# A change to a kernel

A Trainium2 kernel in raw Bass. Each change is traced through the code before it is run; then its result is given, and at the end why.

## The inputs

From the reference program:

~~~python
kernel_name = 'mk_decoder_postln_d1_seqx_r2_1d0daa'
~~~

The reference program's inputs, by name, type and shape:

~~~text
x: float32 [8, 224, 512]
ctx_768: float32 [8, 750, 384]
L0_attn_norm_w: float32 [512]
L0_attn_Wq: float32 [512, 1024]
L0_attn_Wkv: float32 [512, 2048]
L0_attn_Wo: float32 [1024, 512]
L0_attn_q_gamma: float32 [16, 64]
L0_attn_k_gamma: float32 [16, 64]
L0_xattn_Wq: float32 [512, 1024]
L0_xattn_Wk: float32 [384, 1024]
L0_xattn_Wv: float32 [384, 1024]
L0_xattn_Wo: float32 [1024, 512]
L0_xattn_bo: float32 [512]
L0_ffn_w_gate: float32 [2048, 512]
L0_ffn_w_up: float32 [2048, 512]
L0_ffn_w_down: float32 [512, 2048]
~~~

## The kernel

This version passes the check below. Parts that the changes do not touch are left out, as marked.

~~~python
from contextlib import ExitStack
import concourse.bass as bass
from concourse import mybir
ALU = mybir.AluOpType
ACT = mybir.ActivationFunctionType
AX = mybir.AxisListType
F32 = mybir.dt.float32
F32R = mybir.dt.float32r
I32 = mybir.dt.int32
BF16 = mybir.dt.bfloat16
P = 128
BANK = 512
# ... lines 13 to 18 left out
RSQRT_LINKS = 11
# ... lines 20 to 26 left out
class Chain:
    def __init__(self, eng, sem, per_step):
        self.eng, self.sem, self.per, self.n = eng, sem, per_step, 0
    def step(self, at):
        self.at, self.n = at, 0
    def link(self, ins):
        self.n += 1
        ins.then_inc(self.sem, 1)
        self.eng.wait_ge(self.sem, self.at(self.per, self.n))
    def end(self):
        assert self.n == self.per, (self.n, self.per)
def counter(b, g, steps):
    return lambda per, k: b * per + (g * steps * per + k)
# ... lines 40 to 46 left out
def self_attention(nc, x, norm_w, Wq, Wkv, Wo, q_gamma, k_gamma, acc, x1):
    B, N, DM = x.shape
    H, D = q_gamma.shape
    HG = H // GROUPS
    NP = HG // 2
    GC = HG * D
    KC = DM // P
    R = N // 2
    VP = 3 * D
    assert GC == BANK and D == HALF and R <= P
    with ExitStack() as ctx:
        def sb(name, shape, dt=F32):
            return ctx.enter_context(nc.sbuf_tensor("sa_" + name, shape, dt))
        def sem(name):
            return ctx.enter_context(nc.semaphore("sa_" + name))
# ... lines 62 to 64 left out
        stage = sb("stage", [P, 2, KC, GC])
        w_hi = sb("w_hi", [P, 4, KC, GC], F32R)
        w_lo = sb("w_lo", [P, 4, KC, GC], F32R)
        wnorm = sb("wnorm", [R, DM])
        gam = sb("gam", [P, 2, H])
        xin = sb("xin", [R, 2, DM])
        res = sb("res", [R, 2, DM])
# ... lines 72 to 79 left out
        xt_hi = sb("xt_hi", [P, KC, N], F32R)
        xt_lo = sb("xt_lo", [P, KC, N], F32R)
# ... lines 82 to 112 left out
        def pair_view(t, c):
            v = t[:, c, :, :]
            return bass.AP(t, v.offset, [v.ap[0], (VP, NP), (2 * D, 2), (1, D)])
# ... lines 116 to 123 left out
        w_in = [sem("w_in0"), sem("w_in1")]
        w_hi_done = sem("w_hi_done")
        w_done = sem("w_done")
        x_in = sem("x_in")
        res_in = sem("res_in")
# ... lines 129 to 146 left out
        own = sem("own")
# ... lines 148 to 158 left out
        def _(sp):
            sp.dma_start(wnorm[:, :], norm_w.unsqueeze(0).to_broadcast([R, DM])).then_inc(consts, 16)
            for half in range(2):
                for t, gamma in enumerate((q_gamma, k_gamma)):
                    sp.dma_start(gam[HALF * half:HALF * half + D, t, :],
                                 gamma.rearrange("h d -> d h"),
                                 allow_slow_non_contiguous=True).then_inc(consts, 16)
            for g in range(GROUPS):
                c0 = g * GC
                blocks = [Wq[:, c0:c0 + GC], Wkv[:, c0:c0 + GC], Wkv[:, H * D + c0:H * D + c0 + GC], Wo[c0:c0 + GC, :]]
                for i, w in enumerate(blocks):
                    n = 4 * g + i
                    if n >= 2:
                        sp.wait_ge(w_done, n - 1)
                    sp.dma_start(stage[:, n % 2], w.rearrange("(k p) n -> p k n", p=P)).then_inc(w_in[n % 2], 16)
                if g:
                    sp.wait_ge(y_free, B + 1)
                with sp.Fori(0, B) as b:
                    at = counter(b, g, B)
                    sp.wait_ge(xn_done, at(2, 1))
                    sp.dma_start(xin[:, :, :], x[b].rearrange("(c r) n -> r c n", r=R)).then_inc(x_in, 16)
                    sp.wait_ge(drained[slot["Y1"]], step_before("Y1", at))
                    src = acc if g else x
                    sp.dma_start(res[:, :, :], src[b].rearrange("(c r) n -> r c n", r=R)).then_inc(res_in, 16)
        @block.gpsimd
        def _(pool):
# ... lines 185 to 190 left out
            for g in range(GROUPS):
                with pool.Fori(0, B) as b:
                    at = counter(b, g, B)
                    for p in range(NP):
# ... lines 195 to 197 left out
                        pool.tensor_tensor(o_hi[:, p, :], o32[:, p % 2, :], zeros[:, :], ALU.add).then_inc(o_hi_done, 1)
# ... lines 199 to 210 left out
        def _(pe):
# ... lines 212 to 223 left out
            def project(at):
                for t in range(2):
                    pe.wait_ge(drained[slot[f"XT{t}"]], drained_count(f"XT{t}", at))
                for c in range(2):
                    for i, t in enumerate("QKV"):
                        u = f"{t}{c}"
                        pe.wait_ge(drained[slot[u]], free_count(u, at))
                        passes = [(xs, ws, k) for k in range(KC) for xs, ws in ((xt_hi, w_hi), (xt_hi, w_lo), (xt_lo, w_hi))]
# ... lines 232 to 249 left out
            def scores(h, at):
                u = f"S{h}"
                pe.wait_ge(drained[slot[u]], free_count(u, at))
                for t in "QK":
                    pe.wait_ge(drained[slot[f"T{t}{h // 2}"]], drained_count(f"T{t}{h // 2}", at))
# ... lines 255 to 285 left out
            for g in range(GROUPS):
                pe.wait_ge(w_done, 4 * (g + 1))
                with pe.Fori(0, B) as b:
# ... lines 289 to 303 left out
        def _(act):
            def row_squares(at):
                act.wait_ge(x_in, at(16, 16))
                for c in range(2):
                    act.activation(sq[:, c, :], xin[:, c, :], ACT.Square, accum_out=ss[:, c:c + 1]).then_inc(ss_done, 1)
# ... lines 309 to 348 left out
            for g in range(GROUPS):
                if g:
                    act.wait_ge(filled[slot["Y1"]], plan.uses[slot["Y1"]] * g * B)
                for i in range(4):
                    n = 4 * g + i
                    act.wait_ge(w_in[n % 2], 16 * (n // 2 + 1))
                    act.activation(w_hi[:, i], stage[:, n % 2], ACT.Copy).then_inc(w_hi_done, 1)
                with act.Fori(0, B) as b:
# ... lines 357 to 383 left out
        def _(dve):
            chain = Chain(dve, own, 3 * (1 + RSQRT_LINKS) + NP)
            ln_chain = Chain(dve, ln_own, 4 + RSQRT_LINKS)
            def norm_rows(at):
                dve.wait_ge(ss_done, at(2, 2))
                chain.link(dve.tensor_scalar(ms[:, :], ss[:, :], 1.0 / DM, RMS_EPS, ALU.mult, ALU.add))
                rsqrt(dve, chain, ms[:, :], rstd[:, :], newton[:, 0:2])
                for c in range(2):
                    dve.scalar_tensor_tensor(xn[:, c, :], xin[:, c, :], rstd[:, c:c + 1], wnorm[:, :],
                                             ALU.mult, ALU.mult).then_inc(xn_done, 1)
            def norm_heads(c, at):
                for i in range(2):
                    dve.wait_ge(sq_done, at(4, 2 * c + i + 1))
                    dve.tensor_reduce(ssq[:, i, :], sq[:, i, :].rearrange("r (h d) -> r h d", d=D), AX.X, ALU.add).then_inc(sq_used, 1)
                dve.wait_ge(sq_used, at(4, 2 * c + 2))
                sums_q = ssq[:, :, :].rearrange("r t h -> r (t h)")
                chain.link(dve.tensor_scalar(sums_q, sums_q, 1e-24, None, ALU.max))
                rsqrt(dve, chain, sums_q, rq[:, :, :].rearrange("r t h -> r (t h)"), newton[:, :])
                rows = ps(f"Q{c}")[0:R, :].rearrange("r (h d) -> r h d", d=D)
                dve.tensor_tensor(qr[:, c, :, :, :], rows.unsqueeze(2).to_broadcast([R, HG, 2, D]),
                                  rq[:, 0, :].unsqueeze(2).unsqueeze(3).to_broadcast([R, HG, 2, D]),
                                  ALU.mult).then_inc(drained[slot[f"Q{c}"]], 1)
                rows = ps(f"K{c}")[0:R, :].rearrange("r (h d) -> r h d", d=D)
                dve.tensor_tensor(kr[:, c, :].rearrange("r (h d) -> r h d", d=D), rows,
                                  rq[:, 1, :].unsqueeze(2).to_broadcast([R, HG, D]), ALU.mult).then_inc(drained[slot[f"K{c}"]], 1)
            def split_qk(p, at):
                u = f"TQ{p}"
                dve.wait_ge(t_hi_done, at(2 * HG, 4 * p + 2))
                for h in (2 * p, 2 * p + 1):
                    lo = dve.scalar_tensor_tensor(q_lo[:, h, :], ps(u)[:, (h % 2) * N:(h % 2) * N + N],
# ... lines 414 to 416 left out
                for h in (2 * p, 2 * p + 1):
                    p0 = HALF * (h % 2)
                    dve.wait_ge(t_hi_done, at(2 * HG, 4 * p + h % 2 + 3))
                    lo = dve.scalar_tensor_tensor(k_st[HALF - p0:P - p0, h, :], ps(u)[p0:p0 + HALF, 0:N],
# ... lines 421 to 426 left out
            def normalise(p, at):
# ... lines 428 to 431 left out
                chain.link(dve.reciprocal(sums[:, p % 2, :], sums[:, p % 2, :]))
# ... lines 433 to 435 left out
            def finish(at):
                dve.wait_ge(res_in, at(16, 16))
                dve.wait_ge(y_free, at(1, 1))
                for c in range(2):
                    u = f"Y{c}"
                    dve.wait_ge(filled[slot[u]], filled_count(u, at))
                    dve.tensor_tensor(y[:, c, :], ps(u)[0:R, :], res[:, c, :], ALU.add).then_inc(drained[slot[u]], 1)
                if g:
                    for c in range(2):
                        dve.wait_ge(drained[slot[f"Y{c}"]], drained_count(f"Y{c}", at))
                    layernorm(dve, ln_chain, [y[:, 0, :], y[:, 1, :]], stats, mv, rs[:, :], newton[:, 0:2], y_done)
# ... lines 447 to 449 left out
            dve.tensor_scalar(gam[:, :, :], gam[:, :, :], 1.0, float(D) ** 0.5, ALU.add, ALU.mult).then_inc(gam_ready, 1)
            dve.wait_ge(gam_ready, 1)
            for g in range(GROUPS):
# ... lines 453 to 456 left out
                with dve.Fori(0, B) as b:
                    at = counter(b, g, B)
                    chain.step(at)
                    ln_chain.step(counter(b, 0, B))
# ... lines 461 to 484 left out
                    finish(at)
                    chain.end()
                    if g:
                        ln_chain.end()
def cross_attention(nc, x1, ctx, Wq, Wk, Wv, Wo, bo, acc, x2):
    B, N, DM = x1.shape
    _, S, CD = ctx.shape
    H = Wq.shape[1] // HALF
    D = HALF
    HG = H // GROUPS
    NP = HG // 2
    GC = HG * D
    KC, CC = DM // P, CD // P
    R = N // 2
# ... lines 499 to 506 left out
    with ExitStack() as ctx_mem:
        def sb(name, shape, dt=F32):
            return ctx_mem.enter_context(nc.sbuf_tensor("ca_" + name, shape, dt))
        def sem(name):
            return ctx_mem.enter_context(nc.semaphore("ca_" + name))
# ... lines 512 to 516 left out
        stage = sb("stage", [P, KC, GC])
        blocks_k = [KC, CC, CC, KC]
# ... lines 519 to 521 left out
        xin = sb("xin", [R, 2, DM])
        res = sb("res", [R, 2, DM])
        y = sb("y", [R, 2, DM])
        xt_hi = sb("xt_hi", [P, KC, N], F32R)
        xt_lo = sb("xt_lo", [P, KC, N], F32R)
# ... lines 527 to 550 left out
        order += [(f"V{j}", f"T{j % 3}") for j in range(JC)]
        for h in range(HG):
            order += [(f"S{h}.{c}", ("SA", "SB")[c]) for c in range(2)]
            order += [(f"T{h}.{u}", f"T{u}") for u in range(3)]
# ... lines 555 to 564 left out
        w_in = sem("w_in")
        w_hi_done = sem("w_hi_done")
        w_done = sem("w_done")
        x_in = sem("x_in")
        ctx_landed = sem("ctx_landed")
        res_in = sem("res_in")
# ... lines 571 to 584 left out
        own = sem("own")
        HI = {}
        n_hi = 0
        for u, n in [("Q", 4)] + [(f"K{p}", 2) for p in range(NP)] \
                + [(f"V{j}", 1) for j in range(JC)] + [(f"T{h}.{t}", 1) for h in range(HG) for t in range(3)]:
# ... lines 590 to 602 left out
        def two_halves(u, p0, n):
            v = ps(u)[p0:p0 + n, :]
            return bass.AP(ps(u), v.offset, [v.ap[0], (BANK + S // 2 - S1, 2), (1, S // 2)])
        def v_view(j, lo):
            v = v_st[:, j, :, :]
            first, step = (D, D) if lo else (0, 3 * D)
            return bass.AP(v_st, v.offset + first, [v.ap[0], (4 * D, NP), (step, 2), (1, D)])
# ... lines 610 to 612 left out
        def _(sp):
            sp.dma_start(bias[:, :], bo.unsqueeze(0).to_broadcast([R, DM])).then_inc(consts, 16)
            for g in range(GROUPS):
                c0 = g * GC
                for i, w in enumerate((Wq[:, c0:c0 + GC], Wk[:, c0:c0 + GC], Wv[:, c0:c0 + GC], Wo[c0:c0 + GC, :])):
                    if 4 * g + i:
                        sp.wait_ge(w_done, 4 * g + i)
                    sp.dma_start(stage[:, 0:blocks_k[i], :], w.rearrange("(k p) n -> p k n", p=P)).then_inc(w_in, 16)
                if g:
                    sp.wait_ge(y_free, B + 1)
                with sp.Fori(0, B) as b:
                    at = counter(b, g, B)
                    sp.wait_ge(xt_hi_done, at(1, 1))
                    sp.dma_start(xin[:, :, :], x1[b].rearrange("(c r) n -> r c n", r=R)).then_inc(x_in, 16)
                    main = ctx[b, 0:J * (JC - 1), :].rearrange("(j p) n -> p j n", p=J)
                    sp.wait_ge(ct_hi_done, at(2 * CC, 1))
                    sp.dma_start(ctx_in[:, 0:JC - 1, :], main).then_inc(ctx_landed, 16)
                    sp.dma_start(ctx_in[0:JL, JC - 1, :], ctx[b, J * (JC - 1):S, :]).then_inc(ctx_landed, 16)
                    sp.wait_ge(drained[slot["Y1"]], step_before("Y1", at))
                    src = acc if g else x1
                    sp.dma_start(res[:, :, :], src[b].rearrange("(c r) n -> r c n", r=R)).then_inc(res_in, 16)
        @block.gpsimd
        def _(pool):
# ... lines 636 to 639 left out
            for g in range(GROUPS):
                with pool.Fori(0, B) as b:
                    at = counter(b, g, B)
                    for p in range(NP):
# ... lines 644 to 647 left out
                        pool.tensor_tensor(o_hi[:, p, :], o32[:, p % 2, :], zeros[:, :], ALU.add).then_inc(o_hi_done, 1)
# ... lines 649 to 651 left out
                    dst = x2 if g else acc
# ... lines 653 to 657 left out
        def _(pe):
            pe.wait_ge(made, 2)
            def transposes(at):
                pe.wait_ge(x_in, at(16, 16))
                pe.wait_ge(drained[slot["XT"]], free_count("XT", at))
                for k in range(KC):
                    for c in range(2):
                        col = BANK * (k // 2) + (k % 2) * N + c * R
                        mm = pe.transpose(ps("XT")[:, col:col + R], xin[:, c, k * P:k * P + P], ident[0:R, 0:R])
# ... lines 667 to 678 left out
            def project_q(at):
                pe.wait_ge(drained[slot["XT"]], drained_count("XT", at))
                pe.wait_ge(drained[slot["Q"]], free_count("Q", at))
                for p in range(NP):
                    col = BANK * (p // 2) + (p % 2) * N
                    todo = passes(KC, w_hi[0], w_lo[0], xt_hi, xt_lo)
# ... lines 685 to 688 left out
            def project_k(p, at):
# ... lines 690 to 694 left out
                for half in range(2):
                    for n, (k, ws, cs) in enumerate(todo):
                        mm = pe.matmul(ps(u)[:, BANK * half:BANK * half + SH], ws[:, k, p * P:p * P + P],
                                       cs[:, k, half * S1:half * S1 + SH], start=(n == 0), stop=(n == len(todo) - 1))
# ... lines 699 to 707 left out
            def scores(h, c, at):
# ... lines 709 to 712 left out
                for half in range(2):
                    for n, qs in enumerate((q_hi, q_lo)):
                        mm = pe.matmul(ps(u)[0:R, BANK * half:BANK * half + SH], qs[:, h, c * R:c * R + R],
                                       k_st[:, h, half * S1:half * S1 + SH], start=(n == 0), stop=(n == 1))
                mm.then_inc(filled[slot[u]], 1)
            def transpose_weights(h, t, at):
                u = f"T{h}.{t}"
# ... lines 720 to 728 left out
            def values(h, at):
                u = f"O{h}"
                pe.wait_ge(drained[slot[u]], free_count(u, at))
                for j in range(JC):
                    if j % 2 == 0:
                        pe.wait_ge(drained[slot[f"T{h}.{j // 2}"]], drained_count(f"T{h}.{j // 2}", at))
# ... lines 735 to 748 left out
            for g in range(GROUPS):
                pe.wait_ge(w_done, 4 * (g + 1))
                with pe.Fori(0, B) as b:
# ... lines 752 to 771 left out
        def _(act):
            def hi_parts(at):
# ... lines 774 to 776 left out
                for k in range(CC):
                    u = f"CT{k}"
                    act.wait_ge(filled[slot[u]], filled_count(u, at))
                    for half in range(2):
                        j0, j1 = 3 * J * half, (3 * J, S)[half]
                        act.activation(ct_hi[:, k, j0:j1], ps(u)[:, BANK * half:BANK * half + j1 - j0], ACT.Copy).then_inc(ct_hi_done, 1)
                act.wait_ge(filled[slot["Q"]], filled_count("Q", at))
                for odd in range(2):
                    src = ps("Q")[HALF * odd:HALF * odd + HALF, :].rearrange("p (a m) -> p a m", a=2)[:, :, 0:2 * N]
                    src = src.rearrange("p a (c i) -> p a c i", c=2)
                    for half in range(2):
                        act.activation(both_halves(q_hi, HALF * half, odd), src, ACT.Copy).then_inc(hi_done, 1)
# ... lines 789 to 799 left out
            def exponentials(h, c, at):
                u = f"S{h}.{c}"
                act.wait_ge(max_done, at(2 * HG, 2 * h + c + 1))
                act.activation(pr[:, h % 2, c, :].rearrange("r (a s) -> r a s", a=2), two_halves(u, 0, R), ACT.Exp,
                               bias=nmax[:, h % 2, c:c + 1], accum_out=wsum[:, h % 2, c:c + 1]).then_inc(drained[slot[u]], 1)
# ... lines 805 to 807 left out
            def weights_hi(h, t, at):
                u = f"T{h}.{t}"
# ... lines 810 to 819 left out
            for g in range(GROUPS):
                if g:
                    act.wait_ge(filled[slot["Y1"]], plan.uses[slot["Y1"]] * g * B)
                for i in range(4):
                    act.wait_ge(w_in, 16 * (4 * g + i + 1))
                    act.activation(w_hi[i][:, :, :], stage[:, 0:blocks_k[i], :], ACT.Copy,
                                   scale=float(D) ** -0.5 if i == 0 else 1.0).then_inc(w_hi_done, 1)
                with act.Fori(0, B) as b:
# ... lines 828 to 844 left out
        def _(dve):
            ln_chain = Chain(dve, own, 4 + RSQRT_LINKS)
            def lo_parts(at):
# ... lines 848 to 851 left out
                for k in range(CC):
                    u = f"CT{k}"
                    for half in range(2):
                        dve.wait_ge(ct_hi_done, at(2 * CC, 2 * k + half + 2))
                        j0, j1 = 3 * J * half, (3 * J, S)[half]
                        lo = dve.tensor_tensor(ct_lo[:, k, j0:j1], ps(u)[:, BANK * half:BANK * half + j1 - j0],
                                               f32(ct_hi[:, k, j0:j1]), ALU.subtract)
                    lo.then_inc(drained[slot[u]], 1)
                for odd in range(2):
# ... lines 861 to 864 left out
                    for half in range(2):
                        lo = dve.tensor_tensor(both_halves(q_lo, HALF * half, odd), src, f32(both_halves(q_hi, p0, odd)), ALU.subtract)
                lo.then_inc(drained[slot["Q"]], 1)
                for p in range(NP):
                    u = f"K{p}"
                    for odd in range(2):
                        p0 = HALF * odd
                        dve.wait_ge(hi_done, hi_count(u, 1 - odd, at))
                        lo = dve.tensor_tensor(k_st[HALF - p0:P - p0, 2 * p + odd, :].rearrange("p (a s) -> p a s", a=2),
# ... lines 874 to 881 left out
            def maxima(h, c, at):
# ... lines 883 to 885 left out
                dve.tensor_reduce(nmax[:, h % 2, c:c + 1], both, AX.XY, ALU.max, negate=True).then_inc(max_done, 1)
# ... lines 887 to 892 left out
            def weights_lo(h, t, at):
                u = f"T{h}.{t}"
# ... lines 895 to 897 left out
            def add_values(h, at):
# ... lines 899 to 901 left out
                if p >= 2 and h % 2 == 0:
                    dve.wait_ge(o_split, at(NP, p - 1))
                dve.tensor_tensor(o32[p0:p0 + HALF, p % 2, :], ps(u)[p0:p0 + HALF, 0:N], tmp[p0:p0 + HALF, h % 2, :],
                                  ALU.add).then_inc(drained[slot[u]], 1)
            def finish(at):
                dve.wait_ge(res_in, at(16, 16))
                dve.wait_ge(y_free, at(1, 1))
                for c in range(2):
                    u = f"Y{c}"
                    dve.wait_ge(filled[slot[u]], filled_count(u, at))
                    dve.tensor_tensor(y[:, c, :], ps(u)[0:R, 0:DM], res[:, c, :], ALU.add).then_inc(drained[slot[u]], 1)
                    dve.wait_ge(drained[slot[u]], drained_count(u, at))
                    if not g:
                        dve.tensor_tensor(y[:, c, :], y[:, c, :], bias[:, :], ALU.add).then_inc(y_done, 1)
                if g:
                    layernorm(dve, ln_chain, [y[:, 0, :], y[:, 1, :]], stats, mv, rs[:, :], newton[:, :], y_done)
            for used in drained.values():
                dve.sem_inc(used, 1)
            dve.wait_ge(consts, 16)
            for g in range(GROUPS):
                for i in range(4):
                    dve.wait_ge(w_hi_done, 4 * g + i + 1)
                    dve.scalar_tensor_tensor(w_lo[i][:, :, :], stage[:, 0:blocks_k[i], :], float(D) ** -0.5 if i == 0 else 1.0,
                                             f32(w_hi[i][:, :, :]), ALU.mult, ALU.subtract).then_inc(w_done, 1)
                with dve.Fori(0, B) as b:
                    at = counter(b, g, B)
                    ln_chain.step(counter(b, 0, B))
                    lo_parts(at)
                    maxima(0, 0, at)
                    maxima(0, 1, at)
                    for h in range(HG):
                        normalise(h, at)
                        if h + 1 < HG:
                            maxima(h + 1, 0, at)
                            maxima(h + 1, 1, at)
                        for t in range(3):
                            weights_lo(h, t, at)
                        if h:
                            add_values(h - 1, at)
                    add_values(HG - 1, at)
                    finish(at)
                    if g:
                        ln_chain.end()
def rsqrt(dve, chain, x, y, t):
    chain.link(dve.tensor_scalar(t.bitcast(I32), x.bitcast(I32), 1, None, ALU.logical_shift_right))
    chain.link(dve.tensor_scalar(y.bitcast(I32), t.bitcast(I32), -1.0, RSQRT_GUESS, ALU.mult, ALU.add))
    for _ in range(3):
        chain.link(dve.tensor_tensor(t, x, y, ALU.mult))
        chain.link(dve.scalar_tensor_tensor(t, t, -0.5, y, ALU.mult, ALU.mult))
        chain.link(dve.scalar_tensor_tensor(y, t, 1.5, y, ALU.add, ALU.mult))
def layernorm(dve, chain, rows, stats, mv, rs, t, done):
    for c, r in enumerate(rows):
        chain.link(dve.bn_stats(stats[:, c, :], r))
    dve.memset(rs, 0.0)
    for c in range(len(rows)):
        last = dve.bn_aggr(mv[:, c, :], stats[:, c, :])
    chain.link(last)
    chain.link(dve.tensor_scalar(mv[:, :, 1], mv[:, :, 1], LN_EPS, None, ALU.add))
    rsqrt(dve, chain, mv[:, :, 1], rs, t)
    for c, r in enumerate(rows):
        dve.tensor_scalar(r, r, mv[:, c, 0:1], rs[:, c:c + 1], ALU.subtract, ALU.mult).then_inc(done, 1)
def feed_forward(nc, x2, w_gate, w_up, w_down, out):
    M, DM = x2.shape
    F = w_gate.shape[0]
    KC, FC, FB = DM // P, F // P, F // BANK
    T = M // P
    OC = DM // P
    assert M % P == 0 and DM == BANK and FB == 4 and KC == 4
    with ExitStack() as ctx:
        def sb(name, shape, dt=F32):
            return ctx.enter_context(nc.sbuf_tensor("ff_" + name, shape, dt))
        def sem(name):
            return ctx.enter_context(nc.semaphore("ff_" + name))
        gu_ps = [ctx.enter_context(nc.psum_tensor(f"ff_gu{i}", [P, BANK], F32)) for i in range(4)]
        xt_ps = ctx.enter_context(nc.psum_tensor("ff_xt_ps", [P, BANK], BF16))
        ht_ps = [ctx.enter_context(nc.psum_tensor(f"ff_ht_ps{i}", [P, BANK], BF16)) for i in range(2)]
        y_ps = ctx.enter_context(nc.psum_tensor("ff_y_ps", [P, BANK], F32))
        ident = sb("ident", [P, P])
        ident_b = sb("ident_b", [P, P], BF16)
        ones = sb("ones", [P, P])
# ... lines 982 to 988 stand in the diff
        res = sb("res", [P, DM])
        amax = sb("amax", [P, 1])
        xscale = sb("xscale", [P, 1])
        x_unit = sb("x_unit", [P, 2])
        xr = sb("xr", [P, DM])
        xq = sb("xq", [P, DM], BF16)
        xqt = sb("xqt", [P, KC, P], BF16)
        sg = sb("sg", [P, 2, BANK])
        h = sb("h", [P, F])
        hmax = sb("hmax", [P, 1])
        hscale = sb("hscale", [P, 1])
        h_unit = sb("h_unit", [P, 2])
        hq = sb("hq", [P, F], BF16)
        hqt = sb("hqt", [P, FC, P], BF16)
        y = sb("y", [P, DM])
        stats = sb("stats", [P, 1, 6])
        mv = sb("mv", [P, 1, 2])
# ... lines 1006 to 1012 stand in the diff
        wt_filled = [sem("wt_filled0"), sem("wt_filled1")]
        wt_copied = sem("wt_copied")
        x_in = sem("x_in")
        res_in = sem("res_in")
        xq_done = sem("xq_done")
        xt_filled = sem("xt_filled")
        xqt_done = sem("xqt_done")
        gate_filled = sem("gate_filled")
        up_filled = sem("up_filled")
        sg_done = sem("sg_done")
        h_done = sem("h_done")
        hq_done = sem("hq_done")
        ht_filled = sem("ht_filled")
        hqt_done = sem("hqt_done")
        y_filled = sem("y_filled")
        y_summed = sem("y_summed")
        y_done = sem("y_done")
        stored = sem("stored")
        y_free = sem("y_free")
        own = sem("own")
        prep = sem("prep")
        w_src = [w_gate.rearrange("(t p) i -> p t i", p=P), w_up.rearrange("(t p) i -> p t i", p=P),
                 w_down.rearrange("(t p) i -> p t i", p=P)]
        blocks_of = [(FC, KC), (FC, KC), (OC, FC)]
        block = ctx.enter_context(nc.Block())
        @block.sync
        def _(sp):
# ... lines 1040 to 1051 stand in the diff
            pool.sem_inc(y_free, 1)
            pool.memset(ones[:, :], 1.0).then_inc(made, 1)
            pool.wait_ge(made, 3)
            pool.tensor_copy(ident_b[:, :], ident[:, :]).then_inc(made, 1)
            with pool.Fori(0, T) as t:
                pool.wait_ge(y_done, t + 1)
                pool.dma_start(out[bass.ts(t, P), :], y[:, :]).then_inc(stored, 16)
                pool.wait_ge(stored, 16 * t + 16)
                pool.sem_inc(y_free, 1)
            pool.wait_ge(stored, 16 * T)
        @block.tensor
        def _(pe):
            pe.sem_inc(y_filled, 1)
# ... lines 1065 to 1072 stand in the diff
                    for r0 in range(0, rows, 4):
                        if n >= 2:
                            pe.wait_ge(wt_copied, n - 1)
                        for r in range(r0, r0 + 4):
                            at = (r * cols + k) * P
                            mm = pe.transpose(ht_ps[n % 2][:, (r - r0) * P:(r - r0) * P + P], tern[:, m % 2, at:at + P], ident_b[:, :])
                        mm.then_inc(wt_filled[n % 2], 1)
                        n += 1
            pe.wait_ge(wt_copied, n)
            def transpose_x(t):
                pe.wait_ge(xq_done, t + 2)
                pe.wait_ge(xqt_done, t)
                for k in range(KC):
                    mm = pe.transpose(xt_ps[:, k * P:k * P + P], xq[:, k * P:k * P + P], ident_b[:, :])
                mm.then_inc(xt_filled, 1)
            def gate_up(t, first):
                pe.wait_ge(xqt_done, t + 1)
                for f in range(FB):
                    for m, (done, used) in enumerate(((gate_filled, sg_done), (up_filled, h_done))):
                        if not first or f >= 2:
                            pe.wait_ge(used, FB * t + f - 1)
                        for k in range(KC):
                            mm = pe.matmul(gu_ps[(2 * f + m) % 4][:, :], xqt[:, k, :], wt[m][:, k * F + f * BANK:k * F + f * BANK + BANK],
                                           start=(k == 0), stop=(k == KC - 1))
                        mm.then_inc(done, 1)
            def transpose_h(t, first):
                pe.wait_ge(hq_done, t + 1)
                for q in range(FB):
                    if not first or q >= 2:
                        pe.wait_ge(hqt_done, FB * t + q - 1)
                    for j in range(4 * q, 4 * q + 4):
                        mm = pe.transpose(ht_ps[q % 2][:, (j % 4) * P:(j % 4) * P + P], hq[:, j * P:j * P + P], ident_b[:, :])
                    mm.then_inc(ht_filled, 1)
            def down(t):
                pe.wait_ge(hqt_done, FB * t + FB)
                pe.wait_ge(y_summed, t + 1)
                for k in range(FC):
                    mm = pe.matmul(y_ps[:, :], hqt[:, k, :], wt[2][:, k * DM:k * DM + DM], start=(k == 0), stop=(k == FC - 1))
                mm.then_inc(y_filled, 1)
            transpose_x(0)
            gate_up(0, True)
            transpose_x(1)
            gate_up(1, False)
            transpose_h(0, True)
            down(0)
            with pe.Fori(2, T) as t:
                transpose_x(t)
                gate_up(t, False)
                transpose_h(t - 1, False)
                down(t - 1)
            transpose_h(T - 1, False)
# ... lines 1124 to 1131 stand in the diff
                        act.wait_ge(wt_filled[n % 2], n // 2 + 1)
                        at = (k * rows + r0) * P
                        act.activation(wt[m][:, at:at + BANK], ht_ps[n % 2][:, :], ACT.Copy).then_inc(wt_copied, 1)
                        n += 1
            def copy_x(t):
                act.wait_ge(xt_filled, t + 1)
                act.wait_ge(up_filled, FB * t)
                act.activation(xqt[:, :, :], xt_ps[:, :].rearrange("p (k n) -> p k n", k=KC), ACT.Copy).then_inc(xqt_done, 1)
            def silu(t, first):
                for f in range(FB):
                    act.wait_ge(gate_filled, FB * t + f + 1)
                    if not first or f >= 2:
                        act.wait_ge(h_done, FB * t + f - 1)
                    act.activation(sg[:, f % 2, :], gu_ps[(2 * f) % 4][:, :], ACT.Silu, scale=x_unit[:, 0:1]).then_inc(sg_done, 1)
            def copy_h(t):
                for q in range(FB):
                    act.wait_ge(ht_filled, FB * t + q + 1)
                    if q == 0:
                        act.wait_ge(y_filled, t + 1)
                    act.activation(hqt[:, 4 * q:4 * q + 4, :], ht_ps[q % 2][:, :].rearrange("p (k n) -> p k n", k=4),
                                   ACT.Copy).then_inc(hqt_done, 1)
            copy_x(0)
            silu(0, True)
            with act.Fori(1, T) as t:
                copy_x(t)
                silu(t, False)
                copy_h(t - 1)
            copy_h(T - 1)
        @block.vector
        def _(dve):
            for used in (xq_done, y_summed):
                dve.sem_inc(used, 1)
            prepared = Chain(dve, prep, 4)
# ... lines 1165 to 1172 stand in the diff
                prepared.link(dve.tensor_scalar(w, w, wscale[:, m:m + 1], 1.0, ALU.mult, ALU.min))
                prepared.link(dve.tensor_scalar(w, w, -1.0, ROUND, ALU.max, ALU.add))
# ... lines 1175 to 1182 stand in the diff
                chain.link(dve.tensor_scalar(amax[:, :], amax[:, :], 1e-5, None, ALU.max))
                dve.tensor_scalar(x_unit[:, :], wmean[:, 0:2], amax[:, 0:1], 1.0 / 127.0, ALU.mult, ALU.mult)
                chain.link(dve.reciprocal(xscale[:, :], amax[:, :]))
# ... lines 1186 to 1192 stand in the diff
                    dve.scalar_tensor_tensor(h[:, f * BANK:f * BANK + BANK], gu_ps[(2 * f + 1) % 4][:, :], x_unit[:, 1:2],
                                             sg[:, f % 2, :], ALU.mult, ALU.mult).then_inc(h_done, 1)
            def quantise_h(t):
                dve.wait_ge(h_done, FB * t + FB)
                dve.tensor_copy(h_unit[:, 1:2], h_unit[:, 0:1])
                chain.link(dve.tensor_reduce(hmax[:, :], h[:, :], AX.X, ALU.max, apply_absolute_value=True))
                chain.link(dve.tensor_scalar(hmax[:, :], hmax[:, :], 1e-5, None, ALU.max))
                dve.tensor_scalar(h_unit[:, 0:1], wmean[:, 2:3], hmax[:, 0:1], 1.0 / 127.0, ALU.mult, ALU.mult)
                chain.link(dve.reciprocal(hscale[:, :], hmax[:, :]))
                chain.link(dve.tensor_scalar(hscale[:, :], hscale[:, :], 127.0, None, ALU.mult))
                chain.link(dve.tensor_scalar(h[:, :], h[:, :], hscale[:, 0:1], ROUND, ALU.mult, ALU.add))
                dve.wait_ge(ht_filled, FB * t)
                dve.tensor_scalar(hq[:, :], h[:, :], -ROUND, None, ALU.add).then_inc(hq_done, 1)
            def finish(t, unit):
                dve.wait_ge(res_in, 16 * t + 16)
                dve.wait_ge(y_filled, t + 2)
                dve.wait_ge(y_free, t + 1)
                dve.scalar_tensor_tensor(y[:, :], y_ps[:, :], h_unit[:, unit:unit + 1], res[:, :], ALU.mult, ALU.add).then_inc(y_summed, 1)
                dve.wait_ge(y_summed, t + 2)
                layernorm(dve, chain, [y[:, :]], stats, mv, rs[:, 0:1], newton[:, 0:1], y_done)
            dve.memset(h_unit[:, :], 0.0).then_inc(prep, 1)
# ... lines 1214 to 1229 stand in the diff
        return nc.dram_tensor(name, x.shape, F32, kind="Internal").ap()
    acc1, x1, acc2, x2 = rows("acc1"), rows("x1"), rows("acc2"), rows("x2")
    self_attention(nc, x, norm_w, Wq, Wkv, Wo, q_gamma, k_gamma, acc1, x1)
    cross_attention(nc, x1, ctx_768, xWq, xWk, xWv, xWo, bo, acc2, x2)
    feed_forward(nc, x2.rearrange("b n d -> (b n) d"), w_gate, w_up, w_down, out.rearrange("b n d -> (b n) d"))
_INS = ["x", "ctx_768", "L0_attn_norm_w", "L0_attn_Wq", "L0_attn_Wkv", "L0_attn_Wo", "L0_attn_q_gamma", "L0_attn_k_gamma",
        "L0_xattn_Wq", "L0_xattn_Wk", "L0_xattn_Wv", "L0_xattn_Wo", "L0_xattn_bo", "L0_ffn_w_gate", "L0_ffn_w_up", "L0_ffn_w_down"]
def kernel(**inputs):
    import numpy as _np
    import concourse.bacc as _bacc
    from concourse import mybir as _mybir
    from concourse.bass_utils import run_bass_kernel_spmd as _run
    nc = _bacc.Bacc("TRN2", target_bir_lowering=False, num_devices=1)
    arrays, args = {}, []
    for name in _INS:
        a = _np.ascontiguousarray(inputs[name])
        arrays[f"in_{name}_dram"] = a
        args.append(nc.dram_tensor(f"in_{name}_dram", a.shape, _mybir.dt.from_np(a.dtype), kind="ExternalInput").ap())
    shape = inputs["x"].shape
    args.append(nc.dram_tensor("out_dram", shape, _mybir.dt.float32, kind="ExternalOutput").ap())
    decoder_layer(nc, *args)
    r = _run(nc, [arrays], core_ids=[0])
    return r.results[0]["out_dram"]
~~~

## The check

Each version is built for the chip and then run in the instruction-level simulator with its race detector on. The run must end, and the outputs must be finite and agree with the reference within bounds. A version can fail by a data race, a semaphore race, a deadlock, NaN or inf, wrong values, a read of memory that it has not written, or a refusal by the build. The simulator fills memory that was never written with NaN and refuses most reads of bytes that still belong to an earlier tile.

## Change 1, to the kernel above

~~~diff
--- before.py
+++ after.py
@@ -982,7 +982,8 @@
         raw = sb("raw", [P, 2, KC * F])
         tern = sb("tern", [P, 2, KC * F], BF16)
         wt = [sb(f"wt{m}", [P, KC * F], BF16) for m in range(3)]
-        part = sb("part", [P, 3])
+        part = sb("part", [P, 3, 2])
+        mag = sb("mag", [P, KC * F // 2], BF16)
         wmean = sb("wmean", [P, 3])
         wscale = sb("wscale", [P, 3])
         xin = sb("xin", [P, DM])
@@ -1006,7 +1007,7 @@
         rs = sb("rs", [P, 1])
         newton = sb("newton", [P, 1])
         made = sem("made")
-        w_in = [sem("w_in0"), sem("w_in1")]
+        w_in = [[sem(f"w_in{i}_{half}") for half in range(2)] for i in range(2)]
         part_done = sem("part_done")
         total_done = sem("total_done")
         tern_done = sem("tern_done")
@@ -1040,12 +1041,19 @@
             for m in range(3):
                 if m >= 2:
                     sp.wait_ge(tern_done, m - 1)
-                sp.dma_start(raw[:, m % 2, :].rearrange("p (t i) -> p t i", t=blocks_of[m][0]), w_src[m]).then_inc(w_in[m % 2], 16)
-            with sp.Fori(0, T) as t:
-                sp.wait_ge(xq_done, t + 1)
-                sp.dma_start(xin[:, :], x2[bass.ts(t, P), :]).then_inc(x_in, 16)
+                rows = blocks_of[m][0]
+                w = raw[:, m % 2, :].rearrange("p (t i) -> p t i", t=rows)
+                for half in range(2):
+                    of = slice(half * rows // 2, (half + 1) * rows // 2)
+                    sp.dma_start(w[:, of, :], w_src[m][:, of, :]).then_inc(w_in[m % 2][half], 16)
+            sp.dma_start(xin[:, :], x2[0:P, :]).then_inc(x_in, 16)
+            with sp.Fori(0, T - 1) as t:
+                sp.wait_ge(xq_done, t + 2)
+                sp.dma_start(xin[:, :], x2[bass.ds(t * P + P, P), :]).then_inc(x_in, 16)
                 sp.wait_ge(y_summed, t + 1)
                 sp.dma_start(res[:, :], x2[bass.ts(t, P), :]).then_inc(res_in, 16)
+            sp.wait_ge(y_summed, T)
+            sp.dma_start(res[:, :], x2[M - P:M, :]).then_inc(res_in, 16)
         @block.gpsimd
         def _(pool):
             make_identity(pool, ident, made)
@@ -1065,8 +1073,10 @@
             pe.wait_ge(made, 4)
             n = 0
             for m in range(3):
-                pe.wait_ge(part_done, m + 1)
-                pe.matmul(y_ps[:, m:m + 1], ones[:, :], part[:, m:m + 1], start=True, stop=True).then_inc(total_done, 1)
+                pe.wait_ge(part_done, 2 * m + 2)
+                for half in range(2):
+                    mm = pe.matmul(y_ps[:, m:m + 1], ones[:, :], part[:, m, half:half + 1], start=(half == 0), stop=(half == 1))
+                mm.then_inc(total_done, 1)
                 pe.wait_ge(tern_done, m + 1)
                 rows, cols = blocks_of[m]
                 for k in range(cols):
@@ -1124,8 +1134,19 @@
             down(T - 1)
         @block.scalar
         def _(act):
+            def magnitudes(m):
+                for half in range(2):
+                    act.wait_ge(w_in[m % 2][half], 16 * (m // 2 + 1))
+                    if m or half:
+                        act.wait_ge(part_done, 2 * m + half)
+                    c0 = half * KC * F // 2
+                    act.activation(mag[:, :], raw[:, m % 2, c0:c0 + KC * F // 2], ACT.Abs,
+                                   accum_out=part[:, m, half:half + 1]).then_inc(part_done, 1)
             n = 0
+            magnitudes(0)
             for m in range(3):
+                if m + 1 < 3:
+                    magnitudes(m + 1)
                 rows, cols = blocks_of[m]
                 for k in range(cols):
                     for r0 in range(0, rows, 4):
@@ -1165,8 +1186,6 @@
             for m in range(3):
                 prepared.step(lambda per, k: per * m + k)
                 w = raw[:, m % 2, :]
-                dve.wait_ge(w_in[m % 2], 16 * (m // 2 + 1))
-                dve.tensor_reduce(part[:, m:m + 1], w, AX.X, ALU.add, apply_absolute_value=True).then_inc(part_done, 1)
                 dve.wait_ge(total_done, m + 1)
                 prepared.link(dve.tensor_scalar(wmean[:, m:m + 1], y_ps[:, m:m + 1], 1.0 / (DM * F), 1e-5, ALU.mult, ALU.max))
                 prepared.link(dve.reciprocal(wscale[:, m:m + 1], wmean[:, m:m + 1]))
@@ -1175,8 +1194,9 @@
                 if m >= 2:
                     dve.wait_ge(wt_copied, FC * KC // 4 * (m - 1))
                 dve.tensor_scalar(tern[:, m % 2, :], w, -ROUND, None, ALU.add).then_inc(tern_done, 1)
+            X = 5
             LN = 3 + RSQRT_LINKS
-            chain = Chain(dve, own, 5 + 5 + LN)
+            chain = Chain(dve, own, X + 5 + LN)
             def quantise_x(t):
                 dve.wait_ge(x_in, 16 * t + 16)
                 chain.link(dve.tensor_reduce(amax[:, :], xin[:, :], AX.X, ALU.max, apply_absolute_value=True))
@@ -1186,7 +1206,9 @@
                 chain.link(dve.tensor_scalar(xscale[:, :], xscale[:, :], 127.0, None, ALU.mult))
                 chain.link(dve.tensor_scalar(xr[:, :], xin[:, :], xscale[:, 0:1], ROUND, ALU.mult, ALU.add))
                 dve.tensor_scalar(xq[:, :], xr[:, :], -ROUND, None, ALU.add).then_inc(xq_done, 1)
-            def hidden(t):
+            def hidden(t, first):
+                if not first:
+                    dve.wait_ge(hq_done, t)
                 for f in range(FB):
                     dve.wait_ge(sg_done, FB * t + f + 1)
                     dve.wait_ge(up_filled, FB * t + f + 1)
@@ -1214,16 +1236,20 @@
             dve.wait_ge(prep, 3 * 4 + 1)
             chain.step(lambda per, k: k)
             quantise_x(0)
-            hidden(0)
+            hidden(0, True)
+            quantise_x(1)
             quantise_h(0)
-            with dve.Fori(1, T) as t:
-                chain.step(lambda per, k: t * per - LN + k)
-                quantise_x(t)
-                hidden(t)
+            with dve.Fori(1, T - 1) as t:
+                chain.step(lambda per, k: t * per + X - LN + k)
+                hidden(t, False)
+                quantise_x(t + 1)
                 quantise_h(t)
                 finish(t - 1, 1)
                 chain.end()
-            chain.step(lambda per, k: T * per - LN + k)
+            chain.step(lambda per, k: (T - 1) * per + X - LN + k)
+            hidden(T - 1, False)
+            quantise_h(T - 1)
+            finish(T - 2, 1)
             finish(T - 1, 0)
 def decoder_layer(nc, x, ctx_768, norm_w, Wq, Wkv, Wo, q_gamma, k_gamma, xWq, xWk, xWv, xWo, bo, w_gate, w_up, w_down, out):
     def rows(name):
~~~

### Trace

1. Hunks in order.
 - `part` becomes [P, 3, 2]; `mag` [P, 4096] BF16 is new.
 - `w_in` becomes four semaphores, by slot and half.
 - The sync queue loads each weight in two halves and x tile 0 unconditionally. Its loop runs T-1 trips, loading x tile t+1 and `res` tile t; `res` T-1 follows the loop.
 - The tensor queue waits `part_done` 2m+2 and sums two columns into `y_ps[:, m:m+1]`.
 - The scalar queue gains `magnitudes(m)`.
 - The vector queue loses the weight reduce and its `w_in` wait. `hidden` gains an `hq_done` wait.
 - `quantise_x(t + 1)` now sits between `hidden(t)` and `quantise_h(t)`, and the `chain` bases change.

2. Space. The asserts give DM=512 and F=2048, so KC=4 and FC=16. In bytes per partition: raw 65536, tern 32768, wt 49152 and mag 8192 make 155648. The identities and ones add 1280; xin, res, xr and y add 8192; xq and xqt 2048; sg 4096; h 8192; hq and hqt 8192. That is 187648 plus small tiles, well below the roughly 208 KiB in the Trainium skill's SBUF page. It fits.

3. Halves. For m=0, rows=16 gives slices 0:8 and 8:16 of 512 columns, so 4096 each. For m=2, rows=4 gives 0:2 and 2:4 of 2048, again 4096. `c0` = 0 or 4096 matches both, so each half's semaphore covers exactly the bytes its `ACT.Abs` reads.

4. Can two DMAs fill one `w_in` semaphore? Only m=0 and m=2 share a slot. m=2 waits `tern_done` 1, which follows `total_done` 1, then `part_done` 2, then both waits at 16. The waits for m=2 are 16*(2//2+1)=32. The two transfers never overlap on one semaphore, and the same path orders m=2's write of `raw[:, 0]` behind every reader.

5. `mag` and `part`. `mag` is rewritten by each of six activations. Waits before them are none, 1, 2, 3, 4, 5, each equal to the number of activations already issued, so each earlier write has completed. The six `part` columns are distinct. Is the accumulator started afresh each time? The passing `row_squares` writes `ss` with `accum_out` every trip, and no printed line clears it. The ScalarE tables page in the Trainium skill says fp32 results are added, so the BF16 `mag` does not round the sum. Operands are SBUF fp32 in, SBUF BF16 out and an fp32 accumulator.

6. DVE lost its `w_in` wait; may it touch `raw` too early? `dve.wait_ge(total_done, m + 1)` precedes its first use. The increment is on the second matmul, after `pe.wait_ge(part_done, 2 * m + 2)`, and those increments follow ACT's waits on both halves. The in-place scaling is therefore behind both the load and the Abs reads.

7. `y_ps`. `start` at half 0 and plain accumulation at half 1 form one group, with no other group between. Its clearing of the bank's bits leaves earlier columns' data. DVE reads column m before `tern_done` m+1, and PE waits for that before matmul m+1, so there is no bank collision. Two [P,1] columns summed against `ones` give the old total.

8. Preparation deadlock? ACT runs mag(0), mag(1), copies of m=0, mag(2), copies of m=1, copies of m=2. mag(1) needs only unconditional loads. mag(2) needs `tern_done` 1, which needs only mag(0). DVE's third ternary needs `wt_copied` 16, which is the copies of m=0. PE's m=1 total needs `part_done` 4, given before those copies. No cycle appears. `prepared` keeps four links a trip, so 3*4+1 still holds after the memset.

9. Input loads. `xq_done` starts at 1. Trip 0 waits 2 (quantise 0 done), loads x1, waits `y_summed` 1, loads res0. Trip 1 waits 3, loads x2, waits 2 (finish 0), loads res1. Trip T-2 waits T, loads x T-1, waits T-1, loads res T-2. The tail waits T and loads res T-1. `t * P + P` peaks at (T-1)*P, in bounds. Each new load follows the previous tile's consumption, so neither `x_in` nor `res_in` has two transfers in flight.

10. Cycle between sync and vector? The vector order is qx0, hid0, qx1, qh0, then hid1, qx2, qh1, fin0, then hid2, qx3, qh2, fin1. x3 sits behind res1, which needs fin0; fin0 precedes qx3. In general x tile t+1 needs fin(t-2), always earlier on DVE than qx(t+1). That closes.

11. Cycle with tensor and scalar? PE trip t runs transpose_x(t), gate_up(t), transpose_h(t-1), down(t-1). `hidden(t)` needs gate_up(t), which needs qx(t) and h_done through hidden(t) in step. qx(t+1) needs nothing from PE. qh(t) waits `ht_filled` 4t, from transpose_h(t-1), which needs `hq_done` t from the previous DVE trip and ACT's copies. fin(t-1) needs down(t-1), which needs `y_summed` t, from fin(t-2). In the tail, qh(T-1) needs transpose_h(T-2), fin(T-2) needs down(T-2), and down(T-1) needs `y_summed` T from fin(T-2). All close.

12. Does qx(t+1) overwrite `xq` under transpose_x(t)? hidden(t) has waited `up_filled` 4t+4, whose matmuls follow `xqt_done` t+1 and hence `xt_filled` t+1. Safe.

13. Does qx(t+1) overwrite `x_unit` early? ACT's last reader silu(t) is covered by `sg_done` 4t+4 in hidden(t). DVE's own reader is the last op of hidden(t), with no `h_done` wait between now. Two linked operations, the reduce and the max, complete before the `x_unit` write. The PSUM page of the Trainium skill calls the VectorE queue strict FIFO, and here the sequencer waits on completions of later instructions. A read followed by two completed later operations is finished. In the other direction, three links follow the `x_unit` write before hidden(t+1), and `xq_done` leads ACT to it.

14. `h`. hidden(t) overwrites `h`, last read by the unlinked `hq` write of qh(t-1). `dve.wait_ge(hq_done, t)` equals exactly t quantisations (no initial increment), so it covers that read. The first call skips it rightly.

15. `own` counts. LN=14, per=24. Before the loop: 5+5+5=15. Base at t=1: 24+5-14=15. A trip has 5+5+14=24 and `end` agrees. After T-2 trips: 15+24(T-2)=24T-33; the tail base is 24(T-1)-9=24T-33. No wait is loose or unreachable.

16. `h_unit`. qh(t) moves column 0 to column 1, then writes t's unit; fin(t-1, 1) reads t-1's unit. The tail's qh(T-1), fin(T-2, 1), fin(T-1, 0) keep this pairing. The copy's old reader is behind the `y_summed` wait in `finish`.

17. Weighing. No fault was found. The riskiest new access is the `x_unit` rewrite directly after `hidden(t)`; it is closed by `chain.link(dve.tensor_scalar(amax[:, :], amax[:, :], 1e-5, None, ALU.max))` together with the `sg_done` waits. A residual doubt is the builder's view of a BF16 output beside an fp32 accumulator. The forecast is a pass.

Verdict before the run: it passes the check (chance of passing: 88 in 100).

### Result

The version passed the check.

## Why change 1 passed

A near version failed with a data race:

~~~text
RaceCondition: Single-core race (core 0)
WRITE(ff_h) without proper synchronization with prior op READ(ff_h) which is DVE instruction #3371, but this WRITE is only synchronized with DVE instructions through #3370.
Prior Instruction I-5975 : DVE TensorScalarPtr wait:S[ff_ht_filled]>=0 out=[dt.bfloat16@ff_hq_set:[[2048, 128], [1, 2048]]] in=[dt.float32@ff_h_set:[[2048, 128], [1, 2048]], -12582912] op0=AluOpType.add reverse0=False op1=AluOpType.bypass reverse1=False apply_transpose=False is_tensor_scalar_addr=False is_scalar_tensor_tensor=False is_tensor_tensor_scan=False negate_second_output=False  update:S[ff_hq_done]++1
[cut]
~~~

From that version to this one:

~~~diff
--- before.py
+++ after.py
@@ -1047,9 +1047,12 @@
                     of = slice(half * rows // 2, (half + 1) * rows // 2)
                     sp.dma_start(w[:, of, :], w_src[m][:, of, :]).then_inc(w_in[m % 2][half], 16)
-            with sp.Fori(0, T) as t:
-                sp.wait_ge(xq_done, t + 1)
-                sp.dma_start(xin[:, :], x2[bass.ts(t, P), :]).then_inc(x_in, 16)
+            sp.dma_start(xin[:, :], x2[0:P, :]).then_inc(x_in, 16)
+            with sp.Fori(0, T - 1) as t:
+                sp.wait_ge(xq_done, t + 2)
+                sp.dma_start(xin[:, :], x2[bass.ds(t * P + P, P), :]).then_inc(x_in, 16)
                 sp.wait_ge(y_summed, t + 1)
                 sp.dma_start(res[:, :], x2[bass.ts(t, P), :]).then_inc(res_in, 16)
+            sp.wait_ge(y_summed, T)
+            sp.dma_start(res[:, :], x2[M - P:M, :]).then_inc(res_in, 16)
         @block.gpsimd
         def _(pool):
@@ -1204,5 +1207,7 @@
                 chain.link(dve.tensor_scalar(xr[:, :], xin[:, :], xscale[:, 0:1], ROUND, ALU.mult, ALU.add))
                 dve.tensor_scalar(xq[:, :], xr[:, :], -ROUND, None, ALU.add).then_inc(xq_done, 1)
-            def hidden(t):
+            def hidden(t, first):
+                if not first:
+                    dve.wait_ge(hq_done, t)
                 for f in range(FB):
                     dve.wait_ge(sg_done, FB * t + f + 1)
@@ -1232,10 +1237,10 @@
             chain.step(lambda per, k: k)
             quantise_x(0)
-            hidden(0)
+            hidden(0, True)
             quantise_x(1)
             quantise_h(0)
             with dve.Fori(1, T - 1) as t:
                 chain.step(lambda per, k: t * per + X - LN + k)
-                hidden(t)
+                hidden(t, False)
                 quantise_x(t + 1)
                 quantise_h(t)
@@ -1243,5 +1248,5 @@
                 chain.end()
             chain.step(lambda per, k: (T - 1) * per + X - LN + k)
-            hidden(T - 1)
+            hidden(T - 1, False)
             quantise_h(T - 1)
             finish(T - 2, 1)
~~~

The easiest place to break is the edge from `quantise_h(0)` to `hidden(1)`. The last instruction of `quantise_h` reads `h` into `hq` and is not linked, and `hidden(1)` then overwrites `h`. `dve.wait_ge(hq_done, t)` keeps it right: at t=1 it asks for one increment, and `hq_done` has no starting increment.

The near version lacks that wait. Its message names the read: `wait:S[ff_ht_filled]>=0` is `FB * t` at t=0, DVE #3371. The write to `ff_h` is synchronized only through #3370, likely the linked scaling of `h`. The writer is not printed; it is likely the first `scalar_tensor_tensor` of `hidden(1)`. The message shows that issue order on DVE does not order this write after the earlier read; a completion wait or an explicit drain must cover it.

The passing kernel before the change ran `quantise_x(t)` between the two, and its five linked waits covered the read. Moving `quantise_x(t + 1)` after `hidden(t)` removed them. In later trips `finish(t - 1, 1)` stands between, so the first trip is the exposed one.

The sync loop matters too, from the code, not run: in the near version x tile 2 waits behind `y_summed` 2, hence `finish(0)`, which follows `quantise_x(2)`. That cycle would hang.

On a chip. No chip run of this version is shown, and a pass in the simulator leaves that open.

The trace in hindsight. The forecast was right. Step 14 decided it: it names the unlinked `hq` read, as the near run confirms, and counts `hq_done` as t quantisations, as the code shows. Recounted: 187648 bytes, 24 links a trip, base 15, tail base 24T-33, third ternary at `wt_copied` 16. Steps 9 and 10 close the sync cycle that the near version's loop would have. Step 17 ranks the `x_unit` rewrite as riskiest, while the near failure lies on `h`. Step 5's fresh accumulator start rested on `row_squares` and unprinted lines, and step 17 left a doubt about BF16 output beside an fp32 accumulator; the result settles both for the checker only.

To carry over. When a linked block is moved from between an unlinked read and the overwrite of the same buffer, check the first trip for a completion wait covering that read. When a tile is consumed one trip earlier, recheck which waits stand before its load on the issuing queue.
